# A change to a kernel

A Trainium2 kernel in raw Bass. Each change is traced through the code before it is run; then its result is given, and at the end why.

## The inputs

From the reference program:

~~~python
kernel_name = 'mk_cond_resid_d2_seqx_r2_552d44'
~~~

The reference program's inputs, by name, type and shape:

~~~text
x: float32 [4, 1024, 512]
itok_B_0_15: int32 [4]
itok_B_0_2: int32 [4]
L0_cond_fc1_w: float32 [2048, 512]
L0_cond_fc1_b: float32 [2048]
L0_cond_fc2_w: float32 [384, 2048]
L0_cond_fc2_b: float32 [384]
L0_cond_experts_w: float32 [16, 128, 2048]
L0_cond_experts_b: float32 [16, 128]
L1_cond_W1: float32 [512, 128]
L1_cond_b1: float32 [128]
L1_cond_v: float32 [128]
~~~

## The kernel

This version passes the check below. Parts that the changes do not touch are left out, as marked.

~~~python
import concourse.bass as bass
from concourse import mybir
from contextlib import ExitStack
NB, SEQ, D = 4, 1024, 512
HID, SHARED, PART = 2048, 384, 128
A = 128
P = 128
TT = 512
HC, DC, OC = HID // P, D // P, D // P
CH = SEQ // P
CT = TT // P
NEG = -1.0e30
GROUPS = 4
OUTS = 4
# ... lines 15 to 17 left out
SEEN = slice(P + CH, P + 2 * CH)
CNT = slice(P + 2 * CH, P + 3 * CH)
NS, NP_, NC = P + 3 * CH, P + 3 * CH + 1, P + 3 * CH + 2
MW = P + 3 * CH + 4
R_FC1, R_FC2, R_B1, R_V, R_EXP = 0, HC, HC + SHARED // P, HC + SHARED // P + 1, HC + SHARED // P + 2
NFIX, NBR = R_EXP, R_EXP + NB
PAIRS = HC // 2
KH = DC // 2
# ... lines 26 to 51 left out
BANK = {"xn", "attn", "score", "stats", "mT", "bc", "sums", "total", "rd", "pool"}
POST_P = {(0, 2): [("ysum", oc) for oc in range(OC)], (1, 0): [("x1", oc) for oc in range(OC)], (1, 1): [("attn",)],
          (1, 2): [("xn", 0), ("xn", 1)], (2, 0): [("score",), ("xn", 2)], (2, 1): [("xn", 3), ("stats",)],
          (2, 2): [("mT",)], (3, 0): [("bc", 0), ("bc", 1), ("expE",), ("expB",), ("expM",), ("scan",), ("expPW", 0)],
# ... lines 56 to 69 left out
TAIL_ORDER = [("ysum", oc) for oc in range(OC)] + [("x1", oc) for oc in range(OC)] + [
    ("xn", 0), ("xn", 1), ("attn",), ("xn", 2), ("xn", 3), ("score",), ("stats",), ("expE",), ("mT",), ("bc", 0), ("bc", 1),
# ... lines 72 to 75 left out
TAIL_DVE = [("ysum", 0), ("ysum", 1), ("x1", 0), ("ysum", 2), ("x1", 1), ("ysum", 3), ("x1", 2), ("x1", 3), ("xn", 0),
            ("xn", 1), ("score",), ("xn", 2), ("stats",), ("mT",), ("expE",), ("xn", 3), ("bc", 0), ("scan",), ("bc", 1),
            ("expPW", 0), ("total",), ("sums",), ("expPW", 1), ("den",), ("rd", 0, CH)] + [("pool", c) for c in range(CH)]
FULL_BEFORE = {("bc", 0): 1, ("bc", 1): 2, ("sums",): 3, ("rd", 0, CH): 4}
def body(kind):
    rows, job = {}, 0
# ... lines 82 to 88 left out
    if kind == "tail":
        rows["p", 0, 0] = numbered(TAIL_ORDER)
        return rows, job
    for p in range(PAIRS):
        for k in range(3):
            own = (POST_P if kind == "loop" else FIRST_P).get((p, k), [])
            ex = EX_P if kind == "loop" else EX_FIRST
            rows["p", p, k] = numbered([("ex", i) for i, place in enumerate(ex) if place == (p, k)] + own)
    for u in range(HC):
        rows["u", u, 0] = numbered(POST_U.get(u, []) + PREP_U.get(u, []))
    return rows, job
# ... lines 100 to 120 left out
def build(nc, x, tok_e, tok_t, fc1_w, fc2_w, exp_w, exp_b, W1, biases, out):
# ... lines 122 to 124 left out
    with ctx:
        begins = {}
        def sb(name, shape, dt=f32):
            begins[name] = (nc.sbuf_base + 31) // 32 * 32
            return ctx.enter_context(nc.sbuf_tensor(name, shape, dt))
# ... lines 130 to 138 left out
        xch, xcl = sb("xch", [P, BLOCKS, KH, TT], f32r), sb("xcl", [P, BLOCKS, KH, TT], f32r)
        w1c = sb("w1c", [P, BLOCKS, 2, W], f32r)
        w2c = sb("w2c", [P, W2R, 2, D], f32r)
        gb = sb("gb", [P, 2, TT])
        hst = sb("hst", [P, HC, TT])
        hs = sb("hs", [P, HSR, 2, TT], f32r)
        x1T = sb("x1T", [P, OC, TT])
        xnh, xnl = sb("xnh", [P, CH, D], f32r), sb("xnl", [P, CH, D], f32r)
        W1h, W1l = sb("W1h", [P, DC, A], f32r), sb("W1l", [P, DC, A], f32r)
        Ph, Pl = sb("Ph", [P, CH, P], f32r), sb("Pl", [P, CH, P], f32r)
        Ws = sb("Ws", [P, CH, P], f32r)
# ... lines 150 to 157 stand in the diff
        ty = sb("ty", [P, 1], i32)
# ... lines 159 to 175 stand in the diff
        Wf = x1T[:, 2:4, :].rearrange("p a n -> p (a n)")
        oo = x1T
        xra, xrb, exth = over("Ph", "xra", 2), over("Pl", "xrb", 2), over("Ws", "exth", 2)
        xr = [xra[:, 0, :], xra[:, 1, :], xrb[:, 0, :], xrb[:, 1, :]]
        exr = exth[:, 0, :]
        xnhf, xnlf = over("xnh", "stageh", CH), over("xnl", "stagel", CH)
        w1raw = [xnhf[:, 4 + 2 * i:6 + 2 * i, :].rearrange("p a (j n) -> p (a j) n", j=2) for i in range(2)]
        wS = xnlf[:, 4:6, :].rearrange("p a (j n) -> p (a j) n", j=2)
        w2raw = [xnhf[:, i, :] for i in range(4)]
# ... lines 185 to 188 left out
        th = [gb[:, 0, :], exth[:, 1, :]]
        x1h, x1l = [xnh[:, :CT, :], xnh[:, CT:, :]], [xnl[:, :CT, :], xnl[:, CT:, :]]
        x1e = nc.alloc_sbuf_tensor_at("x1e", [P, 2, OC, TT], f32r, offset=begins["hst"] + CH * TT * 4)
        x1he, x1le = x1e[:, 0, :, :], x1e[:, 1, :, :]
# ... lines 193 to 220 left out
        chain = sem("chain")
# ... lines 222 to 226 left out
        den_in, den_exp, den_scan, den_done = sem("den_in"), sem("den_exp"), sem("den_scan"), sem("den_done")
        sumhi = sem("sumhi")
        rd_done, row_sum, xfull_done = sem("rd_done"), sem("row_sum"), sem("xfull_done")
# ... lines 230 to 258 left out
        def units(b, n, per=1, more=0):
# ... lines 260 to 268 left out
        def _(sp):
# ... lines 270 to 314 left out
            def put_rows(kind, b, tasks):
                for task, pos in tasks:
# ... lines 317 to 319 left out
                    rows = last_rows[:, c, :] if kind == "tail" else oo[:, c % OUTS, :]
# ... lines 321 to 324 left out
                    sp.dma_start(batch_of(out, b - 1)[:, c * P:(c + 1) * P, :].rearrange("o p n -> (o p) n"), rows
# ... lines 326 to 407 left out
            def second_half(kind, b):
                gate(sp, mask_done, b)
                sp.dma_start(ty[:, :], batch_of(tok_t, b).rearrange("(o n) -> o n", o=1).to_broadcast([P, 1])).then_inc(type_in, 16)
                for u in range(HC):
# ... lines 412 to 418 left out
                    if u == 12:
                        gate(sp, job_done, job_of(kind, b, at(kind, "u", ("xn", CT - 1))) + 1)
# ... lines 421 to 481 left out
        def _(pool):
            counted = [0]
            def link(ins):
                counted[0] += 1
                ins.then_inc(gstep, 1)
                pool.wait_ge(gstep, counted[0])
            def mark(ap, coef, count, cm, base=0, equal=False, fill=NEG):
                k = 1 if equal else -1
                return nc.gpsimd.affine_select(
                    out=ap, in_=ap, compare_op=ALU.not_equal if equal else ALU.is_ge, fill=fill,
                    base=k * base, pattern=[[k * coef, count]], channel_multiplier=k * cm)
            def sum_w1(p):
# ... lines 494 to 496 left out
                nc.gpsimd.tensor_tensor(wS[:, 0, :], raw[:, 2, :], raw[:, 3, :], ALU.add).then_inc(w1sum, 1)
                pool.wait_ge(w1sum, 4 * p + 1 - 4)
                nc.gpsimd.tensor_tensor(wS[:, 1, :], wS[:, 0, :], raw[:, 0, :], ALU.subtract).then_inc(w1sum, 1)
                pool.wait_ge(w1sum, 4 * p + 2 - 4)
                nc.gpsimd.tensor_tensor(wS[:, 2, :], raw[:, 1, :], wS[:, 1, :], ALU.subtract).then_inc(w1sum, 1)
                pool.wait_ge(w1sum, 4 * p + 3 - 4)
                nc.gpsimd.tensor_tensor(raw[:, 2, :], raw[:, 0, :], raw[:, 2, :], ALU.subtract).then_inc(w1sum, 1)
            nc.gpsimd.memset(E4[:, 0:CT, :].bitcast(f32), 0.0).then_inc(zeros_done, 1)
# ... lines 505 to 511 stand in the diff
                e = pool.value_load(tok_e[b:b + 1].rearrange("(o n) -> o n", o=1), min_val=0, max_val=exp_b.shape[0] - 1)
                pool.dma_start(bcol[:, R_EXP + b:R_EXP + b + 1], batch_of(exp_b, e).rearrange("o p -> p o")).then_inc(expb_in, 16)
            link(nc.gpsimd.memset(E4[:, CT:, :].bitcast(f32), 0.0))
            link(nc.gpsimd.memset(FG[:, :], NEG))
            link(nc.gpsimd.memset(FS[:, :], 0.0))
            for tile in (K0, KS, KP):
# ... lines 518 to 524 stand in the diff
            link(mark(KC[:, TRI], -1, P, 1, equal=True))
            for gr in range(GROUPS):
                rows = slice(32 * gr, 32 * gr + 32)
                link(mark(KS[rows, CROSS], 1, CH, -1))
# ... lines 529 to 537 stand in the diff
            link(nc.gpsimd.memset(KC[:, CNT], float(SEQ - 1)))
            link(nc.gpsimd.iota(cnti[:, 0:CH], pattern=[[-P, CH]], base=SEQ, channel_multiplier=-1))
            link(nc.gpsimd.iota(cnti[:, CH:2 * CH], pattern=[[P, CH]], base=1, channel_multiplier=1))
            link(nc.gpsimd.tensor_copy(KS[:, CNT], cnti[:, 0:CH]))
            link(nc.gpsimd.tensor_copy(KP[:, CNT], cnti[:, CH:2 * CH]))
            nc.gpsimd.memset(kt[:, 0:1], 0.0).then_inc(const_done, 1)
            before_masks, per_mask = counted[0], 10
# ... lines 545 to 551 stand in the diff
                gate(pool, den_in, b * NIN + (2 - NIN))
                gate(pool, chain, b * NCHAIN + (MAX - NCHAIN))
                nc.gpsimd.tensor_tensor(short_of(FG), short_of(FG), twice(m8), ALU.add).then_inc(den_in, 1)
                nc.gpsimd.tensor_tensor(m0[:, :], s8[:, :], m8[:, :], ALU.add).then_inc(den_in, 1)
                gate(pool, den_exp, b * NEXP + (6 - NEXP))
                gate(pool, den_scan, b * NSCAN + (2 - NSCAN))
                nc.gpsimd.tensor_tensor(short_of(FG), short_of(FG), short_of(FS), ALU.mult).then_inc(den_in, 1)
                gate(pool, den_in, b * NIN + (5 - NIN))
                nc.gpsimd.tensor_tensor(m0[:, :], m0[:, :], FG[:, 0:P], ALU.add).then_inc(den_in, 1)
                gate(pool, den_in, b * NIN + (6 - NIN))
                nc.gpsimd.tensor_tensor(m0[:, :], m0[:, :], FG[:, P + 3:2 * P + 3], ALU.add).then_inc(den_in, 1)
                gate(pool, den_in, b * NIN)
                nc.gpsimd.memset(F8[:, 0:1], NEG).then_inc(reset, 1)
                nc.gpsimd.memset(G8[:, P:P + 1], NEG).then_inc(reset, 1)
            def part(kind, b):
# ... lines 567 to 577 left out
                then(nc.gpsimd.tensor_tensor(tyf[:, 3:4], tyf[:, 1:2], tyf[:, 2:3], ALU.add))
                then(nc.gpsimd.tensor_scalar(tyf[:, 3:4], tyf[:, 3:4], -1.0, 1.0, ALU.mult, ALU.add))
                then(nc.gpsimd.tensor_scalar(kt[:, :], KS[:, :], tyf[:, 2:3], None, ALU.mult))
                then(nc.gpsimd.tensor_scalar(TM[:, :], KP[:, :], tyf[:, 1:2], None, ALU.mult))
                then(nc.gpsimd.tensor_tensor(TM[:, :], TM[:, :], kt[:, :], ALU.add))
                then(nc.gpsimd.tensor_scalar(kt[:, :], KC[:, :], tyf[:, 3:4], None, ALU.mult))
                then(nc.gpsimd.tensor_tensor(TM[:, :], TM[:, :], kt[:, :], ALU.add))
                nc.gpsimd.tensor_tensor(TM[:, :], TM[:, :], K0[:, :], ALU.add).then_inc(mask_done, 1)
# ... lines 586 to 588 left out
                for p in range(PAIRS):
                    for k in range(3):
                        for task, pos in LOOP["p", p, k]:
                            if task[0] == "pool":
                                c = task[1]
                                wait_used(pool, kind, b, pos)
                                nc.gpsimd.tensor_tensor(oo[:, c % OUTS, :], oo[:, c % OUTS, :], xnl[:, c, :].bitcast(f32),
                                                        ALU.add).then_inc(row_sum, 1)
            run(pool, part)
        @block.tensor
        def _(pe):
            def three(ps, ah, al, bh, bl, first, last, onto=False):
                nc.tensor.matmul(ps, ah, bh, start=first, stop=False, skip_group_check=onto)
                nc.tensor.matmul(ps, ah, bl, start=False, stop=False, skip_group_check=onto)
                return nc.tensor.matmul(ps, al, bh, start=False, stop=last, skip_group_check=onto)
            def product(kind, b, p, i):
# ... lines 605 to 619 left out
                for k in range(KH):
# ... lines 621 to 623 left out
                    last = three(bank[:, :], w1c[:, w, 0, cols], w1c[:, w, 1, cols], xch[:, x_, k, :], xcl[:, x_, k, :],
                                 k == 0 and i in (P1, P5, P2), k == KH - 1, i not in (P1, P5, P2))
                last.then_inc(fc1_done, 1)
            def plain_pair():
                for i, (w, x_, m) in enumerate(PLAIN):
                    pe.wait_ge(w1lo, PLAIN_W.index(w) + 1)
                    for k in range(KH):
# ... lines 631 to 636 left out
                        last = three(hp[m][:, :], w1c[:, w, 0, cols], w1c[:, w, 1, cols], xh, xl, i < 4 and k == 0, i >= 4 and k == KH - 1)
                    if i > 0:
                        last.then_inc(fc1_done, 1)
# ... lines 640 to 655 left out
            def attn(kind, b, place, tiles, pos):
                t, T = half_of(place, b)
                bank = jb[bank_of(kind, pos)]
                xh, xl = (x1he, x1le) if kind == "tail" else (x1h[t], x1l[t])
                if kind == "first":
                    pe.wait_ge(W1lo, 1)
                for dc in tiles:
                    pe.wait_ge(x1hi, T * OC + (dc + 1))
                    nc.tensor.matmul(bank[:, :], W1h[:, dc, :], xh[:, dc, :], start=dc == 0, stop=False)
                    nc.tensor.matmul(bank[:, :], W1l[:, dc, :], xh[:, dc, :], start=False, stop=False)
                    pe.wait_ge(x1lo, T * OC + (dc + 1))
                    last = nc.tensor.matmul(bank[:, :], W1h[:, dc, :], xl[:, dc, :], start=False, stop=dc == DC - 1)
                return last
# ... lines 669 to 672 left out
            def job(kind, b, place, task, pos):
# ... lines 674 to 678 left out
                if task[0] == "xn":
                    c = task[1]
                    if kind == "first" and c == 0:
                        pe.wait_ge(const_done, 1)
                    pe.wait_ge(ysum, T * OC + OC)
                    for i in range(OC):
                        last = nc.tensor.transpose(bank[:, i * P:(i + 1) * P], x1T[:, i, c * P:(c + 1) * P], ident[:, :])
                elif task[0] == "attn":
                    last = attn(kind, b, place, range(DC) if kind != "tail" else [DC - 1], pos)
                elif task[0] == "score":
                    wait_used(pe, kind, b, at(kind, place, ("attn",)))
# ... lines 690 to 706 stand in the diff
                        c = task[1] * CT + i
                        last = nc.tensor.transpose(bank[:, i * P:(i + 1) * P], mT[:, c:c + 1].to_broadcast([P, P]), ident[:, :])
                elif task[0] == "sums":
                    pe.wait_ge(Elo, b)
                    wait_used(pe, kind, b, at(kind, place, ("xn", CT - 1)))
                    for c in range(CH):
                        nc.tensor.matmul(bank[:, :], E4[:, c, :], xnh[:, c, :], start=(c == 0), stop=False)
# ... lines 714 to 723 stand in the diff
                        own_chunk(kind, b, c, pos)
                    if c % BC == 0:
                        pe.wait_ge(Wlo, b * 2 + (c // BC - 1))
                    if c == 0:
                        wait_used(pe, kind, b, at(kind, place, ("sums",)))
                    last = nc.tensor.matmul(bank[:, :], Ws[:, c, :], Bs[:, :], start=False, stop=True)
                last.then_inc(job_done, 1)
            def step(kind, b, p):
# ... lines 732 to 755 left out
                jobs(2)
            def part(kind, b):
                if kind == "tail":
                    for oc in range(OC):
                        for n in (-2, -1):
                            fc2(kind, b, n, oc)
                    attn(kind, b, "p", range(DC - 1), at(kind, "p", ("attn",)))
                    for task, pos in TAIL["p", 0, 0]:
                        if task[0] == "mT":
# ... lines 765 to 771 stand in the diff
                            own_chunk(kind, b, c, at(kind, "p", ("pool", c)))
                        job(kind, b, "p", task, pos)
                    return
                for p in range(PAIRS):
                    step(kind, b, p)
                for u in range(HC):
                    for oc in range(OC):
                        fc2(kind, b, HC - 2 + u, oc)
                    for task, pos in BODIES[kind]["u", u, 0]:
# ... lines 781 to 787 left out
            for i in range(WARM):
                nc.tensor.matmul(yb[0][:, :], E4[:, 0, :], E4[:, 0:CT, :].rearrange("p c n -> p (c n)"), start=True, stop=True)
            run_out(part)
        @block.scalar
        def _(act):
# ... lines 793 to 830 left out
            def gelu(b, p, order):
# ... lines 832 to 838 left out
                nc.scalar.activation(tile, hA[:, :] if order == 4 else tile, ACT.Gelu, bias=bcol[:, R_FC1 + m:R_FC1 + m + 1]
                                     ).then_inc(gelu_done, 1)
            def gelu_plain(m):
                tile, done = [(gb[:, 0, :], 4), (gb[:, 1, :], 5), (hst[:, 0, :], 6), (hst[:, 1, :], 7)][m]
                act.wait_ge(fc1_done, done)
                nc.scalar.activation(tile, hp[m][:, :], ACT.Gelu, bias=bcol[:, R_FC1 + m % 2:R_FC1 + m % 2 + 1]
# ... lines 845 to 856 left out
            def task_part(kind, b, place, task, pos):
# ... lines 858 to 876 left out
                elif task[0] == "W1":
                    act.wait_ge(W1_in, 16)
                    hi(W1h[:, :, :].rearrange("p c a -> p (c a)"), W1raw).then_inc(W1hi, 1)
                elif task[0] == "x1":
# ... lines 881 to 888 left out
                    hi((x1he if kind == "tail" else x1h[t])[:, oc, :], x1T[:, oc, :]).then_inc(x1hi, 1)
                elif task[0] == "xn":
                    last = hi(xnh[:, t * CT + task[1], :], bank[:, :])
                    if place == "u":
                        act.wait_ge(hslo, units(b, HC + task[1], 1, 1))
                        last = hi(xfull[:, task[1], :], bank[:, :])
                    last.then_inc(xnhi, 1)
                elif task[0] == "full":
                    wait_used(act, kind, b, at(kind, "p", ("xn", task[1])))
                    hi(xfull[:, t * CT + task[1], :], jb[bank_of(kind, at(kind, "p", ("xn", task[1])))][:, :]
                       ).then_inc(xfull_done, 1)
                elif task[0] == "attn":
                    if t == 0:
                        act.wait_ge(hslo, units(b, HC - 2, 1, 1))
                    nc.scalar.activation(th[t], bank[:, :], ACT.Tanh, bias=bcol[:, R_B1:R_B1 + 1]
                                         ).then_inc(bank_read[bank_of(kind, pos)], 1)
                elif task[0] == "expE":
                    act.wait_ge(chain, b * NCHAIN + (EF - NCHAIN))
                    nc.scalar.activation(Ef[:, :], Ef[:, :], ACT.Exp).then_inc(exp_done, 1)
# ... lines 908 to 917 left out
                    split_PW(kind, b, task[1])
                elif task[0] == "sums":
                    hi(Bs[:, :], bank[:, :]).then_inc(sumhi, 1)
            def exps_B(b):
                act.wait_ge(den_in, b * NIN + (1 - NIN))
                nc.scalar.activation(upto(FS), upto(FS), ACT.Exp).then_inc(den_exp, 1)
                act.wait_ge(den_in, b * NIN + (2 - NIN))
                nc.scalar.activation(decay[:, :, :], decay[:, :, :], ACT.Exp).then_inc(den_exp, 1)
                act.wait_ge(chain, b * NCHAIN)
# ... lines 927 to 936 stand in the diff
                wait_used(act, kind, b, at(kind, place, ("bc", h)))
                for tile in (Pf, Wf):
                    nc.scalar.activation(tile[:, half], tile[:, half], ACT.Exp).then_inc(exp_done, 1)
            def split_PW(kind, b, h):
                half, cs = slice(h * TT, (h + 1) * TT), slice(h * BC, (h + 1) * BC)
                act.wait_ge(ex_out[h], b * 64 if kind == "tail" else b * 64 + 64)
                act.wait_ge(exlo, b * 4 if kind == "tail" else b * 4 + 4)
                if kind == "tail":
                    act.wait_ge(ex_in, b * 64 + 16)
# ... lines 946 to 1040 left out
        def _(dve):
            def lo(out_, in_, hi_):
                return nc.vector.tensor_tensor(out_, in_, hi_.bitcast(f32), ALU.subtract)
            def task_part(kind, b, place, task, pos):
                t, T = half_of(place, b)
                bk = bank_of(kind, pos)
                bank, used = jb[bk], bank_read[bk]
                if task[0] in ("score", "stats", "mT", "bc", "total", "rd", "pool"):
# ... lines 1049 to 1056 left out
                    k = task[1]
                    dve.wait_ge(exhi, b * 4 + (k + 1))
                    tiles = slice(4 * (k % 2), 4 * (k % 2) + 4)
                    lo(Pl[:, tiles, :].rearrange("p c n -> p (c n)"), exr, Ph[:, tiles, :].rearrange("p c n -> p (c n)")
                       ).then_inc(exlo, 1)
                elif task[0] == "W1":
                    dve.wait_ge(W1hi, 1)
                    lo(W1l[:, :, :].rearrange("p c a -> p (c a)"), W1raw, W1h[:, :, :].rearrange("p c a -> p (c a)")
                       ).then_inc(W1lo, 1)
# ... lines 1066 to 1072 stand in the diff
                    bias = (bcol[:, R_FC2 + oc:R_FC2 + oc + 1] if oc < OC - 1 else
                            bcol[:, bass.ds(b + (R_EXP + (0 if place == "u" else -1)), 1)])
                    if kind == "first":
                        dve.wait_ge(expb_in, 16 * NB)
                    dve.wait_ge(xres_in[oc], T * 16 + 16)
                    done = (HC - 2) * OC + 2 * oc + 2 if kind == "tail" else (HC - 1) * OC + oc + 1
                    dve.wait_ge(fc2_done, T * (HC * OC) + done)
                    nc.vector.scalar_tensor_tensor(x1T[:, oc, :], yb[oc][:, :], bias, x1T[:, oc, :],
                                                   ALU.add, ALU.add).then_inc(ysum, 1)
                elif task[0] == "x1":
                    oc = task[1]
                    dve.wait_ge(x1hi, T * OC + (oc + 1))
                    if oc == 0 and kind == "loop" and place == "u":
                        dve.wait_ge(row_sum, b * CH)
                    xh, xl = (x1he, x1le) if kind == "tail" else (x1h[t], x1l[t])
                    lo(xl[:, oc, :], x1T[:, oc, :], xh[:, oc, :]).then_inc(x1lo, 1)
                elif task[0] == "xn":
                    c = t * CT + task[1]
                    dve.wait_ge(xnhi, T * CT + (task[1] + 1))
# ... lines 1092 to 1100 stand in the diff
                    nc.vector.tensor_copy(st[:, :], bank[:, 0:2 * CH + 1]).then_inc(used, 1)
                    dve.wait_ge(mask_done, b)
                    wait_used(dve, kind, b, pos)
                    row_maxima(b)
                elif task[0] == "mT":
                    nc.vector.tensor_copy(mT[:, :], bank[:, 0:CH]).then_inc(used, 1)
                elif task[0] == "bc":
                    for i in range(CT):
                        c = task[1] * CT + i
                        nc.vector.scalar_tensor_tensor(Pf[:, c * P:(c + 1) * P], bank[:, i * P:(i + 1) * P], st[:, c:c + 1],
                                                       TM[:, TRI], ALU.add, ALU.add)
                    half = slice(task[1] * TT, (task[1] + 1) * TT)
                    cross = TM[:, P + task[1] * CT:P + (task[1] + 1) * CT]
                    nc.vector.scalar_tensor_tensor(
                        Wf[:, half].rearrange("p (c n) -> p c n", c=CT), bank[:, :].rearrange("p (c n) -> p c n", c=CT),
                        st[:, 2 * CH:2 * CH + 1], cross.unsqueeze(2).to_broadcast([P, CT, P]), ALU.add, ALU.add
                    ).then_inc(used, 1)
                elif task[0] == "expE":
                    diagonal = E4[:, :, :].rearrange("p c n -> p (c n)")
                    dve.wait_ge(exp_done, b * 5 - 4)
                    for gr in range(GROUPS - 1):
                        last = nc.vector.tensor_copy(diagonal[:, 32 * gr:32 * gr + (CH - 1) * (P + 1) + 1:P + 1], Ef[:, :])
                    last.then_inc(Ehi, 1)
                    dve.wait_ge(Ehi, b)
                    gr = GROUPS - 1
                    lo(diagonal[:, 32 * gr:32 * gr + (CH - 1) * (P + 1) + 1:P + 1], Ef[:, :],
                       diagonal[:, 0:(CH - 1) * (P + 1) + 1:P + 1]).then_inc(Elo, 1)
# ... lines 1128 to 1134 left out
                    third = Ws[64:96, cs, :].rearrange("p c n -> p (c n)")
                    lo(third, Wf[64:96, half], third).then_inc(Wlo, 1)
                elif task[0] == "sums":
                    dve.wait_ge(sumhi, b)
                    lo(Bs[32:64, :], bank[32:64, :], Bs[32:64, :]).then_inc(used, 1)
                elif task[0] == "scan":
                    dve.wait_ge(den_exp, b * NEXP + (2 - NEXP))
                    nc.vector.tensor_tensor_scan(FS[:, 1:P + 1], decay[:, 0, :], FS[:, 1:P + 1], 0.0, ALU.mult, ALU.add
                                                 ).then_inc(den_scan, 1)
# ... lines 1144 to 1153 stand in the diff
                    dve.wait_ge(den_in, b * NIN)
                    dve.wait_ge(den_exp, b * NEXP)
                    dve.wait_ge(den_done, b * NDEN + (1 - NDEN))
                    nc.vector.scalar_tensor_tensor(m0[:, :], s8a[:, :], Q8[:, :], m0[:, :], ALU.mult, ALU.add).then_inc(den_done, 1)
                elif task[0] == "rd":
                    cs = slice(task[1], task[2])
                    nc.vector.tensor_tensor(rd[:, cs], bank[:, cs], TM[:, CNT][:, cs], ALU.mult).then_inc(used, 1)
                    wait_used(dve, kind, b, pos)
                    nc.vector.reciprocal(rd[:, cs], rd[:, cs]).then_inc(rd_done, 1)
                elif task[0] == "pool":
# ... lines 1164 to 1170 left out
                    if kind == "tail":
                        if c == 0:
                            dve.wait_ge(xfull_done, CT)
                        nc.vector.scalar_tensor_tensor(last_rows[:, c, :], bank[:, :], rd[:, c:c + 1], xfull[:, c, :],
                                                       ALU.mult, ALU.add).then_inc(used, 1)
                        return
                    nc.vector.scalar_tensor_tensor(oo[:, c % OUTS, :], bank[:, :], rd[:, c:c + 1], xnh[:, c, :].bitcast(f32),
                                                   ALU.mult, ALU.add).then_inc(used, 1)
# ... lines 1179 to 1181 left out
                if x_ in (T1, T3):
                    dve.wait_ge(xr_in[a], b * 32 + (32 + 16 * k))
                if split_before is not None:
                    dve.wait_ge(xlo, splits_of_x(b + 1, k * BLOCKS + X_SPLITS.index(split_before)))
                wait(dve, xsum, sums_of_x(b, 4 * k + X_SUMS.index(x_) - 1))
                nc.vector.tensor_tensor(xr[to], xr[a], xr[c], ALU.subtract).then_inc(xsum, 1)
            def link(ins, b, number):
                ins.then_inc(chain, 1)
                dve.wait_ge(chain, b * NCHAIN + (number - NCHAIN))
# ... lines 1191 to 1207 stand in the diff
            def split_w1(p, g):
                lo_, hi_, _ = W_GROUPS[g]
                raw = wS[:, 0:3, :] if g == 1 else w1raw[p % 2][:, lo_:hi_, :]
                dve.wait_ge(w1hi, 4 * p + g + 1)
                lo(w1c[:, lo_:hi_, 1, :], raw, w1c[:, lo_:hi_, 0, :]).then_inc(w1lo, 1)
            def split_w2(n):
                slot = n % W2R
                dve.wait_ge(w2hi, n + 1)
                lo(w2c[:, slot, 1, :], w2raw[n % 4], w2c[:, slot, 0, :]).then_inc(w2lo, 1)
            def add(b, p, order):
# ... lines 1218 to 1220 left out
                nc.vector.tensor_tensor(tile, bank[:, :], tile, ALU.add).then_inc(add_done, 1)
# ... lines 1222 to 1226 left out
            def step(kind, b, p):
# ... lines 1228 to 1232 left out
                if kind == "first" and p == 1:
                    add(b, p, 1)
                    split_w2(1)
                    split_h(b, 1)
                    add(b, p, 2)
                    split_head(T4, 0)
                    split_head(T4, 1)
                    add(b, p, 3)
# ... lines 1241 to 1243 left out
                else:
# ... lines 1245 to 1248 left out
                    add(b, p, 1)
                    add(b, p, 2)
                tasks(1)
                if kind == "loop" or p > 1:
                    add(b, p, 3)
# ... lines 1254 to 1273 left out
            def sum_w1(p):
                raw = w1raw[p % 2]
                dve.wait_ge(w1raw_in[p % 2], 16 * (p // 2 + 1))
                nc.vector.tensor_tensor(wS[:, 0, :], raw[:, 2, :], raw[:, 3, :], ALU.add).then_inc(w1sum, 1)
# ... lines 1278 to 1344 left out
    columns = lambda a: a.reshape(-1, P).T
# ... lines 1346 to 1364 left out
~~~

## The check

Each version is built for the chip and then run in the instruction-level simulator with its race detector on. The run must end, and the outputs must be finite and agree with the reference within bounds. A version can fail by a data race, a semaphore race, a deadlock, NaN or inf, wrong values, a read of memory that it has not written, or a refusal by the build. The simulator fills memory that was never written with NaN and refuses most reads of bytes that still belong to an earlier tile.

## Change 1, to the kernel above

~~~diff
--- before.py
+++ after.py
@@ -150,8 +150,8 @@
         E4 = sb("E4", [P, CH, P], f32r)
         Bs = sb("Bs", [P, D], f32r)
         ident = sb("ident", [P, P])
-        ones8 = sb("ones8", [CH, P])
-        rep = sb("rep", [CH, GROUPS, 32])
+        ones = sb("ones", [P, P])
+        rep = sb("rep", [P, GROUPS, 32])
         K0, KS, KP, KC = (sb(n, [P, MW]) for n in ("K0", "KS", "KP", "KC"))
         kt = sb("kt", [P, MW])
         TM = sb("TM", [P, MW])
@@ -159,17 +159,18 @@
         tyf = sb("tyf", [P, 4])
         cnti = sb("cnti", [P, 2 * CH], i32)
         bcol = sb("bcol", [P, NBR])
-        vz = sb("vz", [P, CH, CH])
-        s8a, s8 = sb("s8a", [CH, P]), sb("s8", [CH, P])
-        FG, FS = sb("FG", [CH, 2 * (P + 3)]), sb("FS", [CH, 2 * (P + 3)])
+        vz = sb("vz", [P, 2, 32])
+        sel = sb("sel", [P, CH])
+        s8a, s8 = sb("s8a", [P, P]), sb("s8", [P, P])
+        FG, FS = sb("FG", [P, 2 * (P + 3)]), sb("FS", [P, 2 * (P + 3)])
         F8, G8 = FG[:, 0:P + 1], FG[:, P + 2:2 * P + 3]
-        decay = sb("decay", [CH, 2, P])
-        Q8 = sb("Q8", [CH, 1])
-        DG = sb("DG", [CH, CH])
+        decay = sb("decay", [P, 2, P])
+        Q8 = sb("Q8", [P, 1])
+        DG = sb("DG", [P, CH])
         st = sb("st", [P, 2 * CH + 1])
-        t88, m0 = sb("t88", [CH, CH]), sb("m0", [CH, P])
-        mc = sb("mc", [CH, 1])
-        m8, mT = sb("m8", [CH, P]), sb("mT", [P, CH])
+        t88, m0 = sb("t88", [P, CH]), sb("m0", [P, P])
+        mc = sb("mc", [P, 1])
+        m8, mT = sb("m8", [P, P]), sb("mT", [P, CH])
         Ef = sb("Ef", [P, CH])
         rd = sb("rd", [P, CH])
         Pf = x1T[:, 0:2, :].rearrange("p a n -> p (a n)")
@@ -505,7 +506,11 @@
             pool.dma_start(bcol[:, 0:NFIX], biases).then_inc(bias_in, 16)
             link(nc.gpsimd.memset(ident[:, :], 0.0))
             mark(ident[:, :], -1, P, 1, equal=True, fill=1.0).then_inc(const_done, 1)
-            link(nc.gpsimd.memset(ones8[:, :], 1.0))
+            link(nc.gpsimd.memset(ones[:, :], 1.0))
+            link(nc.gpsimd.memset(sel[:, :], 0.0))
+            link(nc.gpsimd.memset(rep[:, :, :], 0.0))
+            for gr in range(GROUPS):
+                link(mark(sel[32 * gr:32 * gr + 32, :], -1, CH, 4, base=gr, equal=True, fill=1.0))
             link(nc.gpsimd.memset(vz[:, :, :], 0.0))
             pool.wait_ge(const_done, 1)
             for b in range(NB):
@@ -518,7 +523,7 @@
                 link(nc.gpsimd.memset(tile[:, :], 0.0))
             link(nc.gpsimd.memset(KC[:, :], 0.0))
             for gr in range(GROUPS):
-                link(nc.gpsimd.tensor_copy(rep[:, gr, :], ident[0:CH, 0:32]))
+                link(nc.gpsimd.tensor_copy(rep[:, gr, 0:CH], sel[:, :]))
             sum_w1(3)
             link(mark(KS[:, TRI], 1, P, -1))
             link(mark(KP[:, TRI], -1, P, 1))
@@ -529,9 +534,9 @@
                 link(mark(KP[rows, CROSS], -1, CH, 1))
                 link(mark(K0[rows, CROSS], -1, CH, 1, equal=True))
                 link(mark(K0[rows, CROSS], 0, CH, 1, base=1 - CH))
-            link(mark(KS[:, SEEN], -1, CH, 1))
-            link(mark(KP[:, SEEN], 1, CH, -1))
-            link(mark(K0[:, SEEN], -1, CH, 1, equal=True))
+                link(mark(KS[rows, SEEN], -1, CH, 4, base=gr))
+                link(mark(KP[rows, SEEN], 1, CH, -4, base=-gr))
+                link(mark(K0[rows, SEEN], -1, CH, 4, base=gr, equal=True))
             link(nc.gpsimd.memset(KS[:, NS:NS + 1], NEG))
             link(nc.gpsimd.memset(KP[:, NP_:NP_ + 1], NEG))
             link(nc.gpsimd.memset(KC[:, NC:NC + 1], NEG))
@@ -545,7 +550,7 @@
             for p in range(4, PAIRS + 1):
                 sum_w1(p)
             def row_sums(b):
-                twice = lambda t: t[:, :].unsqueeze(1).to_broadcast([CH, 2, P])
+                twice = lambda t: t[:, :].unsqueeze(1).to_broadcast([P, 2, P])
                 gate(pool, chain, b * NCHAIN + (BOTH - NCHAIN))
                 nc.gpsimd.tensor_tensor(upto(FS), twice(s8), upto(FG), ALU.subtract).then_inc(den_in, 1)
                 nc.gpsimd.tensor_tensor(decay[:, :, :], short_of(FG), upto(FG), ALU.subtract).then_inc(den_in, 1)
@@ -690,17 +695,17 @@
                     if kind == "first":
                         pe.wait_ge(vz_done, 1)
                     for i in range(CT):
-                        last = nc.tensor.matmul(bank[0:CH, 0:P], vz[:, t * CT + i, :], th[t][:, i * P:(i + 1) * P],
-                                                start=(i == 0), stop=(i == CT - 1))
+                        last = nc.tensor.matmul(bank[32 * i:32 * i + 32, 0:P], vz[:, t, :], th[t][:, i * P:(i + 1) * P],
+                                                start=True, stop=True, tile_position=(0, 32 * i))
                 elif task[0] == "stats":
                     pe.wait_ge(chain, b * NCHAIN + (DIAG - NCHAIN))
-                    nc.tensor.matmul(bank[:, CH:2 * CH], ones8[:, :], DG[:, :], start=True, stop=True)
-                    nc.tensor.transpose(bank[:, 0:CH], s8[:, :], ident[0:CH, 0:CH])
+                    nc.tensor.matmul(bank[:, CH:2 * CH], ones[:, :], DG[:, :], start=True, stop=True)
+                    nc.tensor.matmul(bank[:, 0:CH], s8[:, :], sel[:, :], start=True, stop=True)
                     last = nc.tensor.matmul(bank[:, 2 * CH:2 * CH + 1], rep[:, :, :].rearrange("c g k -> c (g k)"),
                                             F8[:, P:P + 1], start=True, stop=True)
                 elif task[0] == "mT":
                     pe.wait_ge(chain, b * NCHAIN + (MAX - NCHAIN))
-                    last = nc.tensor.matmul(bank[:, 0:CH], m8[:, :], ident[0:CH, 0:CH], start=True, stop=True)
+                    last = nc.tensor.matmul(bank[:, 0:CH], m8[:, :], sel[:, :], start=True, stop=True)
                 elif task[0] == "bc":
                     wait_used(pe, kind, b, at(kind, place, ("mT",)))
                     for i in range(CT):
@@ -714,10 +719,10 @@
                         last = nc.tensor.matmul(bank[:, :], E4[:, c, :], xnl[:, c, :], start=False, stop=(c == CH - 1))
                 elif task[0] == "total":
                     pe.wait_ge(den_scan, b * NSCAN)
-                    last = nc.tensor.matmul(bank[0:CH, 0:CH], ones8[:, 0:CH], DG[:, :], start=True, stop=True)
+                    last = nc.tensor.matmul(bank[:, 0:CH], ones[:, :], DG[:, :], start=True, stop=True)
                 elif task[0] == "rd":
                     pe.wait_ge(den_done, b * NDEN)
-                    last = nc.tensor.matmul(bank[:, 0:CH], m0[:, :], ident[0:CH, 0:CH], start=True, stop=True)
+                    last = nc.tensor.matmul(bank[:, 0:CH], m0[:, :], sel[:, :], start=True, stop=True)
                 elif task[0] == "pool":
                     c = task[1]
                     if kind != "tail":
@@ -765,7 +770,7 @@
                             idle = jb[bank_of(kind, at(kind, "p", ("bc", 1)))]
                             pe.wait_ge(xfull_done, FULL_BEFORE["bc", 1])
                             for i in range(FILLS):
-                                nc.tensor.matmul(idle[32 * (i % 4):32 * (i % 4) + 32, :], W1h[:, 0, 0:32].bitcast(f32), x1he[:, 0, :].bitcast(f32), start=True, stop=True, tile_position=(0, 32 * (i % 4)))
+                                nc.tensor.matmul(idle[:, :], W1h[:, 0, :], x1he[:, 0, :], start=True, stop=True)
                         if task in FULL_BEFORE:
                             pe.wait_ge(xfull_done, FULL_BEFORE[task])
                         for c in range(BC) if task[0] == "rd" else [task[1]] if task[0] == "pool" and task[1] >= BC else []:
@@ -927,10 +932,10 @@
                 nc.scalar.activation(t88[:, :], t88[:, :], ACT.Exp).then_inc(den_exp, 1)
             def exps_M(b):
                 act.wait_ge(den_in, b * NIN + (3 - NIN))
-                nc.scalar.activation(FG[:, 0:P], FG[:, 0:P], ACT.Exp, bias=TM[0:CH, NS:NS + 1]).then_inc(den_exp, 1)
-                nc.scalar.activation(FG[:, P + 3:2 * P + 3], FG[:, P + 3:2 * P + 3], ACT.Exp, bias=TM[0:CH, NP_:NP_ + 1]).then_inc(den_exp, 1)
+                nc.scalar.activation(FG[:, 0:P], FG[:, 0:P], ACT.Exp, bias=TM[:, NS:NS + 1]).then_inc(den_exp, 1)
+                nc.scalar.activation(FG[:, P + 3:2 * P + 3], FG[:, P + 3:2 * P + 3], ACT.Exp, bias=TM[:, NP_:NP_ + 1]).then_inc(den_exp, 1)
                 act.wait_ge(den_in, b * NIN + (4 - NIN))
-                nc.scalar.activation(m0[:, :], m0[:, :], ACT.Exp, bias=TM[0:CH, NC:NC + 1]).then_inc(den_exp, 1)
+                nc.scalar.activation(m0[:, :], m0[:, :], ACT.Exp, bias=TM[:, NC:NC + 1]).then_inc(den_exp, 1)
                 nc.scalar.activation(s8a[:, :], m8[:, :], ACT.Exp, bias=mc[:, :]).then_inc(den_exp, 1)
             def exp_PW(kind, b, place, h):
                 half = slice(h * TT, (h + 1) * TT)
@@ -1066,7 +1071,7 @@
                     dve.wait_ge(const_done, 2)
                     dve.wait_ge(bias_in, 16)
                     diagonal = vz[:, :, :].rearrange("p c n -> p (c n)")
-                    nc.vector.tensor_copy(diagonal[:, ::CH + 1], bcol[:, R_V:R_V + 1].to_broadcast([P, CH])
+                    nc.vector.tensor_copy(diagonal[:, ::33], bcol[:, R_V:R_V + 1].to_broadcast([P, 2])
                                           ).then_inc(vz_done, 1)
                 elif task[0] == "ysum":
                     oc = task[1]
@@ -1092,9 +1097,9 @@
                     lo(xnl[:, c, :], bank[:, :], xnh[:, c, :]).then_inc(used, 1)
                 elif task[0] == "score":
                     if t == 0:
-                        nc.vector.tensor_copy(s8a[:, :], bank[0:CH, 0:P]).then_inc(used, 1)
+                        nc.vector.tensor_copy(s8a[:, :], bank[:, 0:P]).then_inc(used, 1)
                     else:
-                        nc.vector.tensor_tensor(s8[:, :], bank[0:CH, 0:P], s8a[:, :], ALU.add).then_inc(used, 1)
+                        nc.vector.tensor_tensor(s8[:, :], bank[:, 0:P], s8a[:, :], ALU.add).then_inc(used, 1)
                         wait_used(dve, kind, b, pos)
                         maxima(b)
                 elif task[0] == "stats":
@@ -1144,10 +1149,10 @@
                     nc.vector.tensor_tensor_scan(FS[:, 2 * P + 1:P + 1:-1], decay[:, 1, ::-1], FS[:, 2 * P + 1:P + 1:-1], 0.0,
                                                  ALU.mult, ALU.add).then_inc(den_scan, 1)
                     dve.wait_ge(den_scan, b * NSCAN + (1 - NSCAN))
-                    nc.vector.tensor_scalar(DG[:, :], ident[0:CH, 0:CH], FS[:, P:P + 1], None, ALU.mult).then_inc(den_scan, 1)
+                    nc.vector.tensor_scalar(DG[:, :], sel[:, :], FS[:, P:P + 1], None, ALU.mult).then_inc(den_scan, 1)
                 elif task[0] == "total":
                     dve.wait_ge(den_exp, b * NEXP + (3 - NEXP))
-                    nc.vector.tensor_tensor(t88[:, :], bank[0:CH, 0:CH], t88[:, :], ALU.mult).then_inc(used, 1)
+                    nc.vector.tensor_tensor(t88[:, :], bank[:, 0:CH], t88[:, :], ALU.mult).then_inc(used, 1)
                     wait_used(dve, kind, b, pos)
                     nc.vector.reduce_sum(Q8[:, :], t88[:, :], AX.X).then_inc(den_done, 1)
                 elif task[0] == "den":
@@ -1191,17 +1196,17 @@
             def maxima(b):
                 wait(dve, reset, b * 2 - 2)
                 link(nc.vector.tensor_tensor_scan(F8[:, 1:P + 1], s8[:, :], s8[:, :], NEG, ALU.max, ALU.max), b, 1)
-                nc.vector.tensor_scalar(DG[:, :], ident[0:CH, 0:CH], F8[:, P:P + 1], None, ALU.mult).then_inc(chain, 1)
+                nc.vector.tensor_scalar(DG[:, :], sel[:, :], F8[:, P:P + 1], None, ALU.mult).then_inc(chain, 1)
                 nc.vector.tensor_tensor_scan(G8[:, P - 1::-1], s8[:, P - 1::-1], s8[:, P - 1::-1], NEG, ALU.max, ALU.max
                                              ).then_inc(chain, 1)
             def row_maxima(b):
                 nc.vector.tensor_tensor(Ef[:, :], st[:, 0:CH], st[:, CH:2 * CH], ALU.subtract).then_inc(chain, 1)
-                link(nc.vector.tensor_tensor(t88[:, :], st[0:CH, CH:2 * CH], TM[0:CH, SEEN], ALU.add), b, 5)
+                link(nc.vector.tensor_tensor(t88[:, :], st[:, CH:2 * CH], TM[:, SEEN], ALU.add), b, 5)
                 nc.vector.reduce_max(mc[:, :], t88[:, :], AX.X).then_inc(chain, 1)
-                link(nc.vector.tensor_scalar(m0[:, :], s8[:, :], TM[0:CH, NC:NC + 1], None, ALU.add), b, 7)
-                link(nc.vector.scalar_tensor_tensor(m0[:, :], G8[:, 1:P + 1], TM[0:CH, NP_:NP_ + 1], m0[:, :],
+                link(nc.vector.tensor_scalar(m0[:, :], s8[:, :], TM[:, NC:NC + 1], None, ALU.add), b, 7)
+                link(nc.vector.scalar_tensor_tensor(m0[:, :], G8[:, 1:P + 1], TM[:, NP_:NP_ + 1], m0[:, :],
                                                     ALU.add, ALU.max), b, 8)
-                link(nc.vector.scalar_tensor_tensor(m0[:, :], F8[:, 0:P], TM[0:CH, NS:NS + 1], m0[:, :],
+                link(nc.vector.scalar_tensor_tensor(m0[:, :], F8[:, 0:P], TM[:, NS:NS + 1], m0[:, :],
                                                     ALU.add, ALU.max), b, 9)
                 nc.vector.tensor_scalar(m8[:, :], m0[:, :], mc[:, :], -1.0, ALU.max, ALU.mult).then_inc(chain, 1)
                 nc.vector.tensor_scalar(t88[:, :], t88[:, :], mc[:, :], None, ALU.subtract).then_inc(chain, 1)
~~~

### Trace

1. Hunks in the diff's order.
   - Tiles: `ones8` becomes `ones` [P, P] and `rep` becomes [P, GROUPS, 32]. `vz` becomes [P, 2, 32] and `sel` [P, CH] is new. `s8a`, `s8`, `FG`, `FS`, `decay`, `Q8`, `DG`, `t88`, `m0`, `mc` and `m8` go from CH to P partitions.
   - Pool setup: memsets of `ones`, `sel`, `rep`; four marks on `sel`; `rep[:, gr, 0:CH]` copied from `sel`; SEEN marks now made per group. `twice` broadcasts to P partitions.
   - PE: `score` uses four column tiles. `stats`, `mT` and `rd` contract with `sel`. `total` writes all partitions. The tail fills become full f32r matmuls.
   - ACT: biases come from `TM[:, ...]`.
   - DVE: the `vz` diagonal step is 33; `score`, `total`, `scan`, `maxima` and `row_maxima` cover P partitions.

2. Space. A tile reserves its free bytes on all partitions, so only free sizes count. `ones` is 128*4 = 512 bytes, as `ones8` was. `rep` stays 4*32*4 = 512. `vz` is 2*32*4 = 256 against 8*8*4 = 256. The widened tiles keep their free sizes. Only `sel` is added, 32 bytes, which keeps 32-byte alignment. Several large dimensions are in omitted lines, so the total cannot be formed; the growth is small.

3. Where does a chunk's score land? `diagonal[:, ::33]` over 64 elements hits 0 and 33, that is `vz[:, 0, 0]` and `vz[:, 1, 1]`, two elements, matching `to_broadcast([P, 2])`. The matmul `bank[32 * i:32 * i + 32, 0:P], vz[:, t, :]` puts v·th of chunk 4t+i on partition 32i+t, and zeros on the other 31. First: t=0, i=0 gives chunk 0 on partition 0. Middle: t=1, i=0 gives chunk 4 on partition 1. Last: t=1, i=3 gives chunk 7 on partition 97.
   In the t=0 pass partition 32i+1 gets 0, and in the t=1 pass partition 32i gets 0, so `s8 = bank + s8a` is the right sum. All 128 rows of the bank are written before `bank[:, 0:P]` is read.

4. Are four `start=True` writes in one bank safe? Each output is one quadrant, and the Trainium skill's PSUM page gives the zero region as bank times the quadrants written, so none clears another. Row tile is 0 in all four, so they differ only by column tile, which may share a bank. The increment sits on the last matmul; the TensorE page says matmuls complete in program order. `tile_position=(0, 32 * i)` matches the output's start partition. K=128, M=32, N=128 is legal.

5. Does `sel` agree? `mark(sel[32*gr:...], -1, CH, 4, base=gr, equal=True, fill=1.0)` has k=1 and tests gr + 4p - c not equal to 0, with p counted from the slice start, as the CROSS marks need. gr=0, p=0 sets c=0; gr=0, p=1 sets c=4; gr=3, p=1 sets c=7. For p of 2 or more, 4p+gr is at least 8 and nothing is set. This is the mapping of step 3.

6. SEEN. For KS, k=-1 gives c - 4p - gr >= 0, so c >= chunk is kept; the old test was c - p >= 0 with p the chunk. For KP the values are base +gr, -c, +4p, keeping c <= chunk. For K0, gr + 4p - c = 0 is filled with NEG. All three equal the old masks on the new rows. The memsets of the K tiles precede through `link`.

7. `rep` and `stats`. After the zero memset, `rep[p, gr, k] = sel[p, k]` for k < 8. The product puts F8's last value of chunk k on partition 32gr+k, and 0 for k of 8 or more, as the old `ident[0:CH, 0:32]` did. `ones` against `DG = sel * F8[P]` sums one non-zero row per column c, on all 128 output rows. `s8` against `sel` gives s8 transposed in chunk order. Each output has 1, 8 or 8 columns, disjoint, with finished groups, so later clears of bits lose no data.

8. Could unused rows poison the contractions, since 0 times NaN is NaN? Their s8 is 0 and finite.
   - `maxima`: the scans give 0, and the borders hold NEG from the memset over all of `FG`.
   - `row_maxima`, t88: `st + TM[:, SEEN]` is real or about -1e30, with at most a few NEG added, far from fp32 overflow. `mc` is finite.
   - m0 starts from 0 + TM[NC]. If NC is NEG, the G8 and F8 terms with zero bias supply 0. `m8 = -max(m0, mc)`.
   - The exponents of short_of(FG)+m8+bias, s8+m8+NC and m8+mc are all at most about 0, and t88 - mc is at most 0. No infinity arises.

9. The denominators on the unused rows: upto(FS) is 0 - 0, exponential 1. decay is exp(0) or exp(NEG), so the scan stays at or below 128. `DG = sel * FS[P]` is 0 there. `total` gives `ones`^T·DG on every row, so `t88` and `Q8` are finite and the real rows see their chunk sums unchanged. `m0` is finite, and `rd` contracts it with zeros of `sel`. The reciprocal is taken only of real columns.

10. Are the new partitions written before reading? `FG` and `FS` memsets cover `[:, :]`. `s8a` is written by the full `bank[:, 0:P]` copy, `decay` by Pool, `m0`, `t88`, `m8` and `mc` by DVE over `[:, :]`. `reset` memsets `F8[:, 0:1]` and `G8[:, P:P + 1]` on all rows. The definitions of `upto` and `short_of` are left out; their printed results take the tile's own partitions against `twice(...)` of P.

11. Ordering of the constants. Every new Pool instruction goes through `link`, which waits on `gstep`, so no cross-core stale read arises between the `sel` marks and the `rep` copies. Their group slices start at 0, 32, 64 and 96. `counted[0]` is read after all of them, so `before_masks` grows with them. DVE waits `const_done` 2, behind all of Pool's constants, before `vz_done`; the PE reads `sel`, `ones` and `rep` after `chain` increments that DVE makes later. `vz`'s memset precedes the same wait.

12. Wider PSUM footprints: could `score` or `total` now strike a bank quadrant still being read, such as an `xn` bank kept for `full`? The old writes already covered columns 0:P or 0:CH of quadrant 0 in the same bank, where such a reader's data would also lie, and readers of those jobs span all partitions. The job's bank waits lie in omitted lines but count whole-bank uses (`bank_read`, `wait_used`). `FULL_BEFORE` is unchanged.

13. The fills. `idle[:, :]` is [P, 512] from `W1h[:, 0, :]` [P, 128] and `x1he[:, 0, :]` [P, 512], both f32r tiles written through `hi`. One bank, N=512: legal. `pe.wait_ge(xfull_done, FULL_BEFORE["bc", 1])` stands before them as before. The `attn` call ahead of the loop already read both operands after their waits. `bc` 1 then overwrites the bank on the same engine. FILLS is left out; fewer than four old fills would have left quadrants untouched, but the guard is on the whole bank's readers.

14. ACT biases: `TM[:, NS:NS+1]` and its fellows exist on all rows, since the K memsets at NS, NP_ and NC use `[:, ...]`. `exps_M` waits on `den_in`, behind `MAX` in `chain`, which follows `mask_done`; the overwrite of TM for the next batch is guarded at the same instruction as before. The DVE operands that the change touches all start on partition 0, so no two of their SBUF inputs differ in quadrant.

15. Weighing. No fault was met. The riskiest new access is the full-height contraction over unused rows, closed by the zero columns of `vz` from `memset(vz[:, :, :], 0.0)` and the finite values of steps 8 and 9. The residue lies in unseen helpers and the 32 extra bytes. The forecast is a pass.

Verdict before the run: it passes the check (chance of passing: 88 in 100).

### Result

The version passed the check. It also gave the right result on a Trainium2 chip.

## Why change 1 passed

A near version failed with a data race:

~~~text
PsumBankConflict: PSUM bank conflict (core 0): PE WRITE(j1) and the earlier PE WRITE(j1) both use PSUM bank 7, partitions 0-31, and nothing orders them: the earlier instruction is PE instruction #3343 and engine PE is only synchronized with PE instructions through #3339. PSUM collision: two Tensor Engine matmuls from different row tiles (stationary operands at SBUF partitions 0 and 32, tiling mode 32x128) write the same PSUM bank quadrant (partitions 0-127 and 0-127) without ordering. The PE array runs different row tiles of one tiling mode concurrently; on trn2 this is NRT error 1004 (PSUM_COLLISION) at 4 or more fp32 columns per matmul and silently wrong sums at 1-2 columns.
[cut]
~~~

From that version to this one (the hunks that bear on the fault; 13 others are left out):

~~~diff
--- before.py
+++ after.py
@@ -766,5 +771,5 @@
                             pe.wait_ge(xfull_done, FULL_BEFORE["bc", 1])
                             for i in range(FILLS):
-                                nc.tensor.matmul(idle[:, :], W1h[32 * (i % 4):32 * (i % 4) + 32, 0, :], x1he[32 * (i % 4):32 * (i % 4) + 32, 0, :], start=True, stop=True, tile_position=(32 * (i % 4), 0))
+                                nc.tensor.matmul(idle[:, :], W1h[:, 0, :], x1he[:, 0, :], start=True, stop=True)
                         if task in FULL_BEFORE:
                             pe.wait_ge(xfull_done, FULL_BEFORE[task])
~~~

The place most easily broken is the tail's filler matmul into `idle`. In this version it reads `W1h[:, 0, :]` and `x1he[:, 0, :]`: the whole 128-partition contraction, so every fill is one full-array matmul starting at partition 0, and no two fills sit in different row tiles.

The near version writes the same `idle[:, :]` from `W1h[32 * (i % 4):32 * (i % 4) + 32, 0, :]` with `tile_position=(32 * (i % 4), 0)`. Fills i=0 and i=1 have their stationary operands at partitions 0 and 32 and both write all 128 partitions of one bank, with no wait between them. The message says exactly this: partitions 0 and 32, mode 32x128, bank 7, both PE writes to j1. That the pair is i=0 and i=1 is likely but not certain: of the two writes the message numbers only the earlier (#3343), and any later pair of fills i with i % 4 equal to 0 and 1 has the same start partitions.

The rule is in the message and the PSUM page: different row tiles of one tiling mode run concurrently and may not write one bank quadrant without ordering. The kernel before the change, with output slices `idle[32 * (i % 4):32 * (i % 4) + 32, :]` in column tiles, was protected because its fills are all in row tile 0. The new `score` matmuls are safe likewise, with `tile_position=(0, 32 * i)` and disjoint quadrants. The remapping to partition 32i+t agrees across `vz`, `sel`, SEEN and `rep`.

The trace in hindsight. The forecast was right. Steps 3, 5, 6 and 7 decided the values by matching the partition map, and step 4 applied the row-tile rule to `score`. Step 13 cleared the fills by bank size, guard and operands but did not apply that rule to them, though it is what the near version broke; the closing line is the full-height `W1h[:, 0, :]`. Steps 2, 10, 12, 13 and 14 leaned on left-out lines (space total, `upto` and `short_of`, bank waits, `FILLS`, the guard on the overwrite of `TM`). The pass settles for this version the doubts over space, unused rows staying finite and wider PSUM writes; the result on the chip was right too.

To carry over. When small or filler matmuls are re-tiled, list for each pair the tiling mode, the row start of the stationary operand and the bank quadrants written: different row tiles of one tiling mode must not write one bank quadrant unordered, while different column tiles in disjoint quadrants may.
